# A change to a kernel

A Trainium2 kernel in raw Bass. Each change is traced through the code before it is run; then its result is given, and at the end why.

## The inputs

The reference program's inputs, by name, type and shape:

~~~text
L0_attn_a_x: float32 [8, 256, 128]
L0_attn_a_Wq: float32 [128, 128]
L0_attn_a_Wk: float32 [128, 128]
L0_attn_a_Wv: float32 [128, 128]
L0_attn_a_Wo: float32 [128, 128]
L0_attn_a_bo: float32 [128]
L0_attn_b_Wqkv: float32 [384, 128]
L0_attn_b_bqkv: float32 [384]
L0_attn_b_Wo: float32 [128, 128]
L0_attn_b_bo: float32 [128]
L0_ffn_router_w: float32 [16, 128]
L0_ffn_bias: float32 [16]
L0_ffn_gate_w: float32 [16, 128, 128]
L0_ffn_up_w: float32 [16, 128, 128]
L0_ffn_down_w: float32 [16, 128, 128]
L0_ffn_sh_gate_w: float32 [128, 256]
L0_ffn_sh_up_w: float32 [128, 256]
L0_ffn_sh_down_w: float32 [256, 128]
~~~

## The kernel

This version passes the check below. Parts that the changes do not touch are left out, as marked.

~~~python
import concourse.bass as bass
from concourse import mybir
# ... lines 3 to 9 stand in the diff
        self.rs = sem(prefix + "rs")
        self.xn = sem(prefix + "xn")
        self.xt = sem(prefix + "xt")
        self.xs = sem(prefix + "xs")
        self.xl = sem(prefix + "xl")
class AttentionSems:
    def __init__(self, sem, prefix, k):
        self.xv = sem(prefix + "xv")
        self.vm = sem(prefix + "vm")
        self.vd = sem(prefix + "vd")
        self.bo = sem(prefix + "bo")
        self.pj = sem(prefix + "pj")
        self.pv = sem(prefix + "pv")
        self.ot = sem(prefix + "ot")
        self.nt = sem(prefix + "nt")
        self.rd = sem(prefix + "rd")
        self.nm = sem(prefix + "nm")
        self.e1 = sem(prefix + "e1")
        self.ott = sem(prefix + "ott")
        self.e2 = sem(prefix + "e2")
        self.res = sem(prefix + "res")
        self.e4 = sem(prefix + "e4")
        self.th = sem(prefix + "th")
        self.e5 = sem(prefix + "e5")
        self.rv = sem(prefix + "rv")
        self.ct = sem(prefix + "ct")
        self.cb = sem(prefix + "cb")
        if k == 0:
            self.s1 = sem(prefix + "s1")
            self.rl = sem(prefix + "rl")
            self.ph = sem(prefix + "ph")
            self.kx = sem(prefix + "kx")
            self.h3 = sem(prefix + "h3")
            self.pm = sem(prefix + "pm")
            self.mk = sem(prefix + "mk")
            self.dn = sem(prefix + "dn")
        else:
            self.px = sem(prefix + "px")
            self.hp = sem(prefix + "hp")
            self.qs = sem(prefix + "qs")
            self.mt = sem(prefix + "mt")
            self.q2 = sem(prefix + "q2")
            self.s1 = [sem(prefix + "s1a"), sem(prefix + "s1b")]
            self.mx = [sem(prefix + "mxa"), sem(prefix + "mxb")]
            self.s2 = [sem(prefix + "s2a"), sem(prefix + "s2b")]
            self.ex = [sem(prefix + "exa"), sem(prefix + "exb")]
class ExpertSems:
    def __init__(self, sem, prefix):
        self.g = sem(prefix + "g")
        self.u = sem(prefix + "u")
        self.cr = sem(prefix + "cr")
        self.cl = [sem(f"{prefix}cl{i}") for i in range(CBUFS)]
        self.th = sem(prefix + "th")
        self.b = sem(prefix + "b")
        self.gg = sem(prefix + "gg")
        self.gh = sem(prefix + "gh")
        self.gl = sem(prefix + "gl")
        self.d = sem(prefix + "d")
        self.yt = sem(prefix + "yt")
        self.e1 = sem(prefix + "e1")
        self.res = sem(prefix + "res")
def hybrid_block(nc, ins, out):
# ... lines 72 to 78 left out
    P = 128
    BATCH, SEQ, DM = x_in.shape
    TOKENS = BATCH * SEQ
    TILES = TOKENS // P
    CT = 4
    CHUNK = CT * P
    CHUNKS = TILES // CT
    H = 16
    HD = DM // H
    HG = 4
    BPC = CHUNK // SEQ
    SLOTS = HG * BPC
    EXPERTS = router_w.shape[0]
    SHARED = 2
    UNITS = EXPERTS + SHARED
# ... lines 94 to 98 left out
    SOFTMAX_SCALE = float(HD) ** -0.5
# ... lines 100 to 104 left out
    with ctx:
        def sb(name, shape, dt=f32):
            return ctx.enter_context(nc.sbuf_tensor(name, shape, dt))
        def sem(name):
            return ctx.enter_context(nc.semaphore(name))
        X = sb("X", [P, TILES, DM])
        XH = sb("XH", [P, TOKENS], f32r)
        XL = sb("XL", [P, TOKENS], f32r)
        CB = sb("CB", [EXPERTS, TOKENS])
# ... lines 114 to 121 left out
        PT = sb("PT", [P, 2, 4, CHUNK])
        V = sb("V", [P, 2, CT, H, 32])
# ... lines 124 to 128 left out
        XN = sb("XN", [P, CT, DM])
        XS = sb("XS", [P, CHUNK])
        XV = sb("XV", [P, CHUNK])
# ... lines 132 to 137 left out
        WQH = sb("WQH", [P, 2, DM], f32r)
        WQL = sb("WQL", [P, 2, DM], f32r)
        WV = sb("WV", [P, 2, DM])
        WO = sb("WO", [P, 2, DM])
        RT = sb("RT", [P, EXPERTS])
        BO = sb("BO", [P, 2, DM])
        BV = sb("BV", [P, H, HD])
        RB = sb("RB", [P, EXPERTS])
        BROW = PHI[0:1, 0, 0:3 * DM]
        SROW = PQ[0:1, 0:2 * H * 32].rearrange("p (w x) -> p w x", w=2)
        MROW = PQ[0:1, 2 * H * 32:2 * H * 32 + (2 + HG) * P].rearrange("p (w x) -> p w x", w=2 + HG)
        COL = sb("COL", [P, 10 + HG])
        ident = sb("ident", [P, P])
        STT_ = sb("LNST", [P, CT, 6])
# ... lines 152 to 157 stand in the diff
        RS0 = sb("RS0", [P, TILES])
        NH = sb("NH", [P, CT])
        EPS = sb("EPS", [P, CT])
# ... lines 161 to 164 left out
        TH64 = sb("TH64", [P, TILES, EXPERTS])
        SC = sb("SC", [P, CT, EXPERTS])
# ... lines 167 to 184 left out
        C = sb("C", [P, CT, EXPERTS])
# ... lines 186 to 194 left out
        BANK = [S4[:, i, :] for i in range(4)]
        BANK += [ctx.enter_context(nc.psum_tensor(f"bank{i}", [P, 512], f32)) for i in range(4, 8)]
        S = BANK[0:4]
        OT, PJ, MT, TP = BANK[4:8]
# ... lines 199 to 212 left out
        s_pc = sem("pool_constants_done")
# ... lines 214 to 219 left out
        s_cd = sem("columns_done")
        s_wqh = sem("first_qk_high_done")
        s_wql = sem("first_qk_low_done")
# ... lines 223 to 229 stand in the diff
            return t[:, bass.ds(c * n, n)]
        def tiles(c):
            return X[:, bass.ds(c * CT, CT), :]
# ... lines 233 to 236 left out
        def product_read(eng, F, c, u):
# ... lines 238 to 241 left out
            else:
                eng.wait_ge(F.b, c * EXPERTS + u - SHARED + 1)
        def item(i):
            return i // SLOTS, (i % SLOTS) // BPC, i % BPC
# ... lines 246 to 263 stand in the diff
                    if k == 1:
                        for u in LATE_UNITS.get(n, ()):
                            unit(0, CHUNKS, u, False, True, False)
                    slot(k, n)
                for u in range(UNITS):
                    for n in LATE_SLOTS[k].get(u, ()):
                        slot(k, n)
                    unit(k, 0, u, True, False, True)
                with eng.Fori(1, CHUNKS - 1) as c:
# ... lines 273 to 280 left out
        def _(sp):
# ... lines 282 to 285 left out
            def piece(p):
                dst = stage[:, p % 2, :, :, :]
# ... lines 288 to 321 left out
            for k in range(2):
                for c in range(CHUNKS):
                    rows(k, c)
            store(CHUNKS - 1)
            sp.wait_ge(s_out, 16 * CHUNKS)
        @block.gpsimd
        def _(pool):
            pool.memset(ident[:, :], 0.0).then_inc(s_id, 1)
            pool.wait_ge(s_id, 1)
            pool.affine_select(out=ident[:, :], in_=ident[:, :], compare_op=ALU.not_equal, fill=1.0, base=0,
# ... lines 332 to 337 stand in the diff
                pool.wait_ge(LN[0].mv, c + 1)
                pool.tensor_tensor(VE0[:, c * CT:(c + 1) * CT], MV0[:, c * CT:(c + 1) * CT, 1], EPS[:, :], ALU.add)\
                    .then_inc(LN[0].ve, 1)
                pool.wait_ge(LN[0].ve, c + 1)
                pool.tensor_tensor(RS0[:, c * CT:(c + 1) * CT], VE0[:, c * CT:(c + 1) * CT], NH[:, :], ALU.pow)\
                    .then_inc(LN[0].rs, 1)
            pool.memset(V[:, :, :, :, :], 0.0)
# ... lines 345 to 347 left out
            pool.memset(MASK[:, :, :], 1.0).then_inc(s_pc, 1)
            pool.wait_ge(s_pc, 2)
            pool.memset(V[:, :, :, :, HD:HD + 1], 1.0)
            for k in (0, 2):
# ... lines 352 to 357 stand in the diff
                pool.wait_ge(L.ve, c + 1)
                pool.tensor_tensor(RS[:, :], VE[:, :], NH[:, :], ALU.pow).then_inc(L.rs, 1)
            def slot(k, n):
                A, L, Lnext = AT[k], LN[2 * k], LN[2 * k + 1]
                c, g = n // SLOTS, n % SLOTS
                cur = 0 <= n < ITEMS
                def masked_scores(i):
                    part = PT[:, i % 2, 3, 0:3 * P].rearrange("p (a b) -> p a b", a=3)[:, 0:3:2, :]
# ... lines 366 to 372 stand in the diff
                        pool.wait_ge(A.s1, 4 * (SLOTS * (c - 1) + 2 * j + 2))
                    pool.tensor_tensor(KX[:, j, :], PK, COL[:, 10 + j:11 + j].broadcast_to([P, CHUNK]),
                                       ALU.mult).then_inc(A.kx, 1)
                def split_rows(p):
                    cc, j, b = item(p)
                    pool.wait_ge(A.px, p + 1)
                    pool.tensor_tensor(HP[:, p % 2, :], PHI[:, p % 2, :], COL[:, 8 + b:9 + b].broadcast_to([P, CHUNK]),
                                       ALU.mult).then_inc(A.hp, 1)
                    pool.wait_ge(A.hp, p + 1)
                    if cc:
                        pool.wait_ge(A.s2[1], 2 * (SLOTS * (cc - 1) + 2 * j + 2))
                    elif p == 2:
                        pool.wait_ge(FF[0].d, UNITS * CHUNKS)
                    pool.tensor_tensor((KS if b else QS)[:, j, :], PHI[:, p % 2, :],
                                       HP[:, p % 2, :].bitcast(f32), ALU.subtract).then_inc(A.qs, 1)
# ... lines 388 to 402 stand in the diff
                    if c:
                        pool.wait_ge(A.vm, c)
                    pool.tensor_tensor(XV[:, :], ch(XH, c, CHUNK).bitcast(f32), ch(XL, c, CHUNK).bitcast(f32),
                                       ALU.add).then_inc(A.xv, 1)
                if cur and g == 6:
                    if k == 0 and c == 0:
# ... lines 409 to 417 stand in the diff
            def unit(k, c, u, cur, prev, more):
                F = FF[k]
                n = c * UNITS + u
                if cur if u >= 1 else prev:
                    pool.wait_ge(F.gh, n)
                    if u >= 4 or prev:
# ... lines 424 to 432 stand in the diff
            layers(pool, slot, unit)
        @block.scalar
        def _(act):
# ... lines 436 to 438 left out
            act.dma_start(nat[0:EXPERTS, 8, :], router_w).then_inc(s_nat, 16)
# ... lines 440 to 466 left out
            def slot(k, n):
                A, L, Lnext = AT[k], LN[2 * k], LN[2 * k + 1]
                c, g = n // SLOTS, n % SLOTS
                def features(w):
                    bank = MT if w else PJ
                    act.wait_ge(A.pj, 2 * c + w + 1)
                    if c:
                        act.wait_ge(A.ph, 2 * c + w - 1)
                    act.activation(PHI[:, w, :], bank[:, :], ACT.Exp)
                    act.activation(bank[:, :], bank[:, :], ACT.Relu).then_inc(A.rl, 1)
# ... lines 477 to 483 left out
                def rows(p):
                    cc, j, b = item(p)
# ... lines 486 to 490 left out
                def probabilities(x, i):
# ... lines 492 to 496 left out
                    if i >= 2:
                        act.wait_ge(A.pv, i - 1)
                    act.activation(PT[:, i % 2, 2 * x:2 * x + 2, :], S4[:, 2 * x:2 * x + 2, :], ACT.Exp,
                                   scale=SOFTMAX_SCALE).then_inc(A.ex[x], 1)
                def output():
                    q = (n - 6) // 2
                    if n % 2 == 0 and 0 <= q < PAIRS:
                        act.wait_ge(A.pv, 2 * q + 2)
                        if q:
                            act.wait_ge(A.nt, q)
                        act.activation(OTS[:, :], OT[:, :], ACT.Copy).then_inc(A.ot, 1)
                if k == 0 and n in PIECE_SLOTS:
                    p = PIECE_SLOTS.index(n)
# ... lines 510 to 539 stand in the diff
                if cur:
                    act.wait_ge(F.g, n + 1)
                    if u < SHARED and prev:
                        product_read(act, F, c - 1, u)
                    if u == 0 and not prev:
                        act.wait_ge(A.pv, ITEMS - 1)
                    act.activation(TH[:, u, :] if u < SHARED else G[u % 3][:, :], G[u % 3][:, :], ACT.Silu).then_inc(F.th, 1)
                if cur if u >= 1 else prev:
                    act.wait_ge(F.gg, n)
                    if u >= 4 or prev:
                        act.wait_ge(F.d, n - 3)
                    act.activation(GH[:, (u - 1) % 3, :], GG[:, (u - 1) % 3, :], ACT.Copy).then_inc(F.gh, 1)
# ... lines 552 to 558 stand in the diff
                    act.activation(ch(CB, c + 1, CHUNK), TP[0:EXPERTS, :], ACT.Copy).then_inc(A.cb, 1)
            layers(act, slot, unit)
        @block.tensor
        def _(pe):
            def three(out, wh, wl, vh, vl, start=True, stop=True):
                pe.matmul(out, wh, vh, start=start, stop=False)
                pe.matmul(out, wh, vl, start=False, stop=False)
                return pe.matmul(out, wl, vh, start=False, stop=stop)
# ... lines 567 to 570 left out
            pe.transpose(BANK[3][:, 0:EXPERTS], nat[0:EXPERTS, 8, :], ident[0:EXPERTS, 0:EXPERTS]).then_inc(s_wt, 1)
# ... lines 572 to 586 left out
            for w in range(2 + HG):
                i = pe.matmul(BANK[2][:, 24 + w:25 + w], MROW[:, w, :], ident[0:1, 0:1], start=True, stop=True)
            i.then_inc(s_col, 1)
            for c in range(1, CHUNKS):
# ... lines 591 to 593 left out
                    pe.wait_ge(s_wqh, 1)
                first_turn(c)
            pe.wait_ge(s_wql, 1)
# ... lines 597 to 608 stand in the diff
                    pe.wait_ge(A.kx, HG * cc + j + 1)
                    if i == 0:
                        pe.wait_ge(s_w1, 1)
                        pe.wait_ge(s_cd, 1)
                        pe.wait_ge(L.xl, CHUNKS)
# ... lines 614 to 622 left out
                def projection(p):
                    cc, j, b = item(p)
                    if p % SLOTS == 0:
                        pe.wait_ge(L.xl, cc + 1)
                    if p == 0:
                        pe.wait_ge(s_qkl, 1)
# ... lines 629 to 634 stand in the diff
                    if not 0 <= i < ITEMS:
                        return
                    cc, j, b = item(i)
# ... lines 638 to 641 left out
                    elif i == 1:
# ... lines 643 to 650 left out
                def maxima(i):
                    if not 0 <= i < ITEMS:
                        return
                    for x in range(2):
                        pe.wait_ge(A.mx[x], i + 1)
                    if i:
                        pe.wait_ge(A.q2, i)
                    else:
                        pe.wait_ge(FF[0].yt, CHUNKS)
                    for t in range(2):
                        m = pe.transpose(MT[:, P * t:P * (t + 1)], MEXP[:, i % 2, t, :], ident[:, :])
                    m.then_inc(A.mt, 1)
                def scores_less_maxima(x, i):
                    if not 0 <= i < ITEMS:
                        return
                    cc, j, b = item(i)
# ... lines 667 to 678 left out
                def values_product(i):
                    if not 0 <= i < ITEMS:
                        return
                    cc, j, b = item(i)
# ... lines 683 to 692 left out
                    for kt in range(2):
                        q0 = kt * P if k == 0 else 0
                        for h in range(4):
                            src = PT[:, i % 2, h, SEQ * kt:SEQ * (kt + 1) - q0]
                            m = pe.matmul(OT[32 * h:32 * (h + 1), SEQ * b + q0:SEQ * (b + 1)],
                                          V[:, cc % 2, 2 * b + kt, HG * h + j if k == 0 else HG * j + h, :], src,
                                          start=(kt == 0), stop=(kt == 1), skip_group_check=True)
                    m.then_inc(A.pv, 1)
                def output_turn():
                    q = (n - 7) // 2
                    if n % 2 == 0 or not 0 <= q < PAIRS:
                        return
# ... lines 705 to 746 stand in the diff
                        for t in range(CT):
# ... lines 748 to 796 stand in the diff
                n = c * UNITS + u
                if cur:
                    if u == 0:
                        pe.wait_ge(L.xl, c + 1)
                    if u == 0 and not prev:
                        if k == 0:
                            pe.wait_ge(A.mk, ITEMS)
                            pe.wait_ge(A.h3, ITEMS)
                            pe.wait_ge(s_wl, PIECES)
                        else:
                            pe.wait_ge(A.ex[0], ITEMS)
# ... lines 808 to 813 stand in the diff
                            pe.wait_ge(A.px, ITEMS)
                    vh, vl = ch(XH, c, CHUNK), ch(XL, c, CHUNK)
                    w = weights_of(u)
                    if u >= 3 or prev:
                        pe.wait_ge(F.gg, n - 2)
                    three(G[u % 3][:, :], WH[:, w, 0, :], WL[:, w, 0, :], vh, vl).then_inc(F.g, 1)
                    if u >= 3 or prev:
                        product_read(pe, F, c, u - 3)
                    three(U[u % 3][:, :], WH[:, w, 1, :], WL[:, w, 1, :], vh, vl).then_inc(F.u, 1)
                if cur if u >= 3 else prev:
                    du = (u - 3) % UNITS
                    w = weights_of(du)
                    pe.wait_ge(F.gl, n - 2)
                    if du == 0 and prev:
                        pe.wait_ge(F.yt, c)
                    if du == 0 and not prev and k == 1:
                        pe.wait_ge(A.q2, ITEMS)
                    three(Y[:, :], WH[:, w, 2, :], WL[:, w, 2, :], GH[:, du % 3, :], GL[:, du % 3, :],
                          start=(du == 0), stop=(du == UNITS - 1)).then_inc(F.d, 1)
                if prev and u == 4:
                    pe.wait_ge(F.yt, c)
# ... lines 835 to 853 stand in the diff
            dve.memset(SROW[:, :, :], 0.0)
            dve.memset(MROW[:, :, :], 0.0).then_inc(s_row2s, 1)
            dve.wait_ge(s_row2s, 1)
            srow = SROW[:, :, :].rearrange("p w (h c) -> p w h c", h=H)
            mrow = MROW[:, :, :].rearrange("p w (h c) -> p w h c", h=4)
            brow = BROW[:, :].rearrange("p (h c) -> p h c", h=H)
            dve.memset(srow[:, 1, :, 3 * HD:3 * HD + 1], -1.0)
            dve.memset(mrow[:, 0, :, 2 * HD:3 * HD], 1.0)
            dve.memset(mrow[:, 1, :, HD:2 * HD], 1.0)
            for j in range(HG):
                dve.memset(mrow[:, 2 + j, :, HD * j:HD * (j + 1)], 1.0)
            def norm_stats(L, c):
                dve.memset(junk[:, :], 0.0)
                for t in range(CT):
                    i = dve.bn_stats(out=STT_[:, t, :], in_=X[:, bass.ds(c * CT + t, 1), :].rearrange("p a d -> p (a d)"))
                i.then_inc(L.st, 1)
# ... lines 870 to 884 left out
            def norm_apply(L, c, part=range(CT)):
                dve.wait_ge(L.mv, c + 1)
                dve.wait_ge(L.rs, c + 1)
                for t in part:
                    i = dve.tensor_scalar(XN[:, t, :], X[:, bass.ds(c * CT + t, 1), :].rearrange("p a d -> p (a d)"),
                                          MV[:, t, 0:1], RS[:, t:t + 1], ALU.subtract, ALU.mult)
                i.then_inc(L.xn, 1)
# ... lines 892 to 913 left out
            def first_low_half(c):
                dve.wait_ge(LN[0].xs, c + 1)
                part = slice(c * CHUNK, (c + 1) * CHUNK)
# ... lines 917 to 944 left out
            def route(A, c, part):
# ... lines 946 to 1022 left out
            def slot(k, n):
                A, L, Lnext = AT[k], LN[2 * k], LN[2 * k + 1]
# ... lines 1025 to 1035 left out
                def features(w):
                    dve.wait_ge(A.rl, 2 * c + w + 1)
                    if w and c:
                        dve.wait_ge(A.kx, HG * c)
                    dve.scalar_tensor_tensor(out=PK if w else ch(PQ, c, CHUNK), in0=PHI[:, w, :], scalar=1.0,
                                             in1=(MT if w else PJ)[:, :], op0=ALU.min, op1=ALU.add).then_inc(A.ph, 1)
                def maxima(x, i):
                    if not 0 <= i < ITEMS:
                        return
                    dve.wait_ge(A.s1[x], 2 * i + 2)
                    if i >= 2:
                        dve.wait_ge(A.mt, i - 1)
                    top = MEXP[:, i % 2, :, :].rearrange("p t (h c) -> p h t c", h=4)[:, 2 * x:2 * x + 2, :, 3 * HD]
                    dve.tensor_reduce(top, S4[:, 2 * x:2 * x + 2, :].rearrange("p h (t k) -> p h t k", t=2),
                                      AX.X, ALU.max).then_inc(A.mx[x], 1)
                def queries_with_maxima(i):
                    if not 0 <= i < ITEMS:
                        return
                    cc, j, b = item(i)
# ... lines 1055 to 1057 left out
                    dve.tensor_tensor(Q2[:, i % 2, :], MT[:, 0:SEQ], QS[:, j, SEQ * b:SEQ * (b + 1)].bitcast(f32),
                                      ALU.add).then_inc(A.q2, 1)
                def values():
# ... lines 1061 to 1075 stand in the diff
                        return
                    cc, j = q // HG, q % HG
                    o = TP[:, :].rearrange("p (t h c) -> p t h c", t=CT, h=4)
                    dve.wait_ge(A.nt, q + 1)
                    if k == 0:
                        dve.tensor_scalar(DEN[:, :, :], o[:, :, :, HD], DEN_EPS, None, ALU.add).then_inc(A.dn, 1)
                        dve.wait_ge(A.dn, q + 1)
                        dve.reciprocal(RDEN[:, :, :], DEN[:, :, :]).then_inc(A.rd, 1)
                    else:
                        dve.reciprocal(RDEN[:, :, :], o[:, :, :, HD]).then_inc(A.rd, 1)
                    dve.wait_ge(A.rd, q + 1)
                    if j == 0 and cc:
                        dve.wait_ge(A.e1, cc)
                    if k == 0:
                        tok = OTOK[:, :, :].rearrange("p t (h j c) -> p t h j c", h=4, j=HG)[:, :, :, j, :]
                    else:
                        tok = OTOK[:, :, 32 * j:32 * (j + 1)].rearrange("p t (h c) -> p t h c", h=4)
                    dve.tensor_tensor(tok, o[:, :, :, 0:HD], RDEN[:, :, :].unsqueeze(3).broadcast_to([P, CT, 4, HD]),
                                      ALU.mult).then_inc(A.nm, 1)
                def residual():
                    dve.wait_ge(A.e2, c - 1)
# ... lines 1097 to 1129 stand in the diff
                n = c * UNITS + u
                if cur:
                    ab, gg = AB[:, u % 2, :], GG[:, u % 3, :]
                    if u < SHARED:
                        dve.wait_ge(F.th, n + 1)
                        dve.wait_ge(F.u, n + 1)
                        if prev:
                            dve.wait_ge(F.gl, n - 2)
                        elif u == 0:
                            dve.wait_ge(AT[k].pv, ITEMS)
                        dve.tensor_tensor(gg, TH[:, u, :], U[u % 3][:, :], ALU.mult).then_inc(F.gg, 1)
                    else:
                        e = u - SHARED
                        dve.wait_ge(F.cl[e % CBUFS], 16 * (c * (EXPERTS // CBUFS) + e // CBUFS + 1))
                        dve.wait_ge(F.u, n + 1)
                        dve.tensor_tensor(ab, CS[:, e % CBUFS, :], U[u % 3][:, :], ALU.mult).then_inc(F.b, 1)
                        dve.wait_ge(F.th, n + 1)
                        dve.wait_ge(F.b, c * EXPERTS + e + 1)
                        if u >= 3 or prev:
                            dve.wait_ge(F.gl, n - 2)
                        dve.tensor_tensor(gg, ab, G[u % 3][:, :], ALU.mult).then_inc(F.gg, 1)
                if prev and u == 5:
                    dve.wait_ge(F.e1, c)
                    dve.tensor_tensor(tiles(c - 1).rearrange("p a d -> p (a d)"), TP[:, :],
# ... lines 1154 to 1160 stand in the diff
                if more:
                    for part in ROUTE_AT[prev].get(u, ()):
                        route(AT[k], c + 1, part)
# ... lines 1164 to 1184 left out
~~~

## The check

Each version is built for the chip and then run in the instruction-level simulator with its race detector on. The run must end, and the outputs must be finite and agree with the reference within bounds. A version can fail by a data race, a semaphore race, a deadlock, NaN or inf, wrong values, a read of memory that it has not written, or a refusal by the build. The simulator fills memory that was never written with NaN and refuses most reads of bytes that still belong to an earlier tile.

## Change 1, to the kernel above

~~~diff
--- before.py
+++ after.py
@@ -3,7 +3,9 @@
 from contextlib import ExitStack
 CBUFS = 4
 class NormSems:
-    def __init__(self, sem, prefix):
+    def __init__(self, sem, prefix, shifted):
+        if shifted:
+            self.nb = sem(prefix + "nb")
         self.st = sem(prefix + "st")
         self.mv = sem(prefix + "mv")
         self.ve = sem(prefix + "ve")
@@ -152,6 +154,9 @@
         MV = sb("MV", [P, CT, 2])
         VE = sb("VE", [P, CT])
         RS = sb("RS", [P, CT])
+        RM = sb("RM", [P, CT])
+        NB = sb("NB", [P, CT])
+        NEG = sb("NEG", [P, CT])
         ST0 = sb("ST0", [P, TILES, 6])
         MV0 = sb("MV0", [P, TILES, 2])
         VE0 = sb("VE0", [P, TILES])
@@ -223,7 +228,7 @@
         s_qkh = sem("qk_high_done")
         s_qkl = sem("qk_low_done")
         s_out = sem("stored")
-        LN = [NormSems(sem, f"ln{k}_") for k in range(4)]
+        LN = [NormSems(sem, f"ln{k}_", k % 2) for k in range(4)]
         AT = [AttentionSems(sem, f"at{k}_", k) for k in range(2)]
         FF = [ExpertSems(sem, f"ff{k}_") for k in range(2)]
         def ch(t, c, n):
@@ -246,18 +251,23 @@
         ITEMS = SLOTS * CHUNKS
         PAIRS = ITEMS // 2
         PIECE_SLOTS = [5, 7, 13, 15, 21, 23]
-        ROUTE_SLOTS = {SLOTS * 3 + p: p for p in range(8)}
-        WEIGHTS_SLOT = 33
-        FIRST_SLOT = [0, -1]
+        ROUTE_SLOTS = [{24: (0,), 25: (1,), 26: (2,), 27: (3,), 28: (4,), 29: (5,), 30: (6,), 31: (7,)},
+                       {27: (0,), 28: (1,), 29: (2,), 30: (3,), 31: (4,), 32: (5,), 33: (6, 7)}]
+        WEIGHTS_SLOT = [32, 34]
+        ROUTER_SLOT = [22, 26]
+        FIRST_SLOT = [0, -2]
         UNIT_SLOT = [35, 36]
-        LATE_SLOTS = [{1: (35, 36), 2: (37,), 3: (38,), 4: (39,), 5: (40,), 6: (41,), 7: (42,), 8: (43,), 9: (44,)},
-                      {1: (36,), 2: (37,), 3: (38,), 4: (39,), 5: (40,), 6: (41,), 7: (42,), 8: (43,), 9: (44,)}]
-        LATE_UNITS = {-1: (0, 1, 2), 1: (3, 4, 5), 2: (6, 7), 3: (8, 9), 4: (10, 11), 5: (12, 13), 6: (14,), 7: (15,)}
+        LATE_SLOTS = [{1: (35, 36), 2: (37,), 3: (38, 39), 4: (40,), 5: (41,), 6: (42,), 7: (43,), 8: (44,), 9: (45,),
+                       10: (46,)},
+                      {1: (36,), 2: (37,), 3: (38, 39), 4: (40,), 5: (41, 42), 6: (43,), 7: (44,),
+                       8: (45, 46, 47, 48, 49), 10: (50,)}]
+        LATE_UNITS = {-2: (0, 1, 2), -1: (3,), 0: (4, 5), 1: (6, 7), 2: (8, 9, 10), 3: (11, 12), 4: (13, 14, 15),
+                      5: (16,), 6: (17,)}
         ROUTE_AT = {False: {0: (0,), 1: (1,), 2: (2,), 3: (3,), 4: (4,), 6: (5,), 8: (6,), 9: (7,)},
-                    True: {0: (0, 1), 1: (2,), 2: (3,), 3: (4,), 4: (5,), 6: (6, 7)}}
-        WEIGHTS_UNIT = {False: 13, True: 8}
-        STATS_AT = {7: (0, 1), 8: (2, 3)}
-        APPLY_AT = {11: (0, 1), 12: (2, 3)}
+                    True: {0: (0,), 1: (1,), 2: (2,), 4: (3,), 6: (4,), 7: (5,), 8: (6, 7)}}
+        WEIGHTS_UNIT = {False: 13, True: 10}
+        STATS_AT = {9: (0, 1), 10: (2, 3)}
+        APPLY_AT = {13: (0, 1), 14: (2, 3)}
         def layers(eng, slot, unit):
             for k in range(2):
                 for n in range(FIRST_SLOT[k], UNIT_SLOT[k]):
@@ -332,6 +342,7 @@
                                pattern=[[-1, P]], channel_multiplier=1).then_inc(s_id, 1)
             pool.memset(NH[:, :], -0.5)
             pool.memset(EPS[:, :], LN_EPS)
+            pool.memset(NEG[:, :], -1.0)
             pool.memset(QKR, 0.0).then_inc(s_pc, 1)
             pool.wait_ge(s_pc, 1)
             for c in range(CHUNKS):
@@ -352,6 +363,12 @@
                 i = pool.affine_select(out=MASK[:, k, :], in_=MASK[:, k, :], compare_op=ALU.is_ge, fill=0.0, base=0,
                                        pattern=[[1, P]], channel_multiplier=-1)
             i.then_inc(s_pc, 1)
+            def scale_and_shift(L, c):
+                norm_pool(L, c)
+                pool.wait_ge(L.rs, c + 1)
+                pool.tensor_tensor(RM[:, :], MV[:, :, 0], RS[:, :], ALU.mult).then_inc(L.nb, 1)
+                pool.wait_ge(L.nb, 2 * c + 1)
+                pool.tensor_tensor(NB[:, :], RM[:, :], NEG[:, :], ALU.mult).then_inc(L.nb, 1)
             def norm_pool(L, c):
                 pool.wait_ge(L.mv, c + 1)
                 pool.tensor_tensor(VE[:, :], MV[:, :, 1], EPS[:, :], ALU.add).then_inc(L.ve, 1)
@@ -366,7 +383,7 @@
                     pool.wait_ge(A.h3, i + 1)
                     pool.tensor_tensor(part, part, MASK[:, 0:3:2, :], ALU.mult).then_inc(A.pm, 1)
                 def head_keys(j):
-                    if n == 1:
+                    if n == 2:
                         pool.wait_ge(s_cd, 1)
                     pool.wait_ge(A.ph, 2 * c + 2)
                     if c:
@@ -388,15 +405,15 @@
                 if k == 0:
                     if 0 <= n - 3 < ITEMS:
                         masked_scores(n - 3)
-                    if cur and 1 <= g <= HG:
-                        head_keys(g - 1)
+                    if cur and 2 <= g < 2 + HG:
+                        head_keys(g - 2)
                     if n in PIECE_SLOTS:
                         p = PIECE_SLOTS.index(n)
                         part = slice(UPP * p, UPP * (p + 1))
                         pool.wait_ge(s_wh, p + 1)
                         pool.tensor_tensor(flat(WL[:, part, :, :]), flat(stage[:, p % 2, :, :, :]),
                                            flat(WH[:, part, :, :]).bitcast(f32), ALU.subtract).then_inc(s_wl, 1)
-                elif n + 1 < ITEMS:
+                elif 0 <= n + 1 < ITEMS:
                     split_rows(n + 1)
                 if cur and g == 0:
                     pool.wait_ge(L.xl, c + 1)
@@ -409,9 +426,9 @@
                         pool.wait_ge(s_bc, 16 * 4)
                     pool.tensor_tensor(tiles(c), tiles(c), BO[:, k, :].unsqueeze(1).broadcast_to([P, CT, DM]),
                                        ALU.add).then_inc(A.bo, 1)
-                if n >= 17 and g == 1:
-                    norm_pool(Lnext, c - 2)
-                if n >= 19 and g == 3:
+                if n >= 18 and g == 2 and c - 2 < CHUNKS:
+                    scale_and_shift(Lnext, c - 2)
+                if n >= 21 and g == 5 and c - 2 < CHUNKS:
                     pool.wait_ge(Lnext.xs, c - 1)
                     pool.tensor_tensor(ch(XL, c - 2, CHUNK), XS[:, :], ch(XH, c - 2, CHUNK).bitcast(f32),
                                        ALU.subtract).then_inc(Lnext.xl, 1)
@@ -424,9 +441,9 @@
                         pool.wait_ge(F.d, n - 3)
                     pool.tensor_tensor(GL[:, (u - 1) % 3, :], GG[:, (u - 1) % 3, :],
                                        GH[:, (u - 1) % 3, :].bitcast(f32), ALU.subtract).then_inc(F.gl, 1)
-                if prev and u == 10 and k == 0:
+                if prev and u == 12 and k == 0:
                     norm_pool(LN[2], c - 1)
-                if prev and u == 15 and k == 0:
+                if prev and u == 17 and k == 0:
                     pool.wait_ge(LN[2].xs, c)
                     pool.tensor_tensor(ch(XL, c - 1, CHUNK), XS[:, :], ch(XH, c - 1, CHUNK).bitcast(f32),
                                        ALU.subtract).then_inc(LN[2].xl, 1)
@@ -510,30 +527,45 @@
                     act.wait_ge(s_raw[p], 16 * (6 if p == PIECES - 1 else 3))
                     act.activation(flat(WH[:, UPP * p:UPP * (p + 1), :, :]), flat(stage[:, p % 2, :, :, :]),
                                    ACT.Copy).then_inc(s_wh, 1)
-                if n == WEIGHTS_SLOT + 1:
+                if n == WEIGHTS_SLOT[k] + 1:
                     act.wait_ge(A.e5, 1)
-                    act.activation(CB[:, 0:CHUNK], TP[0:EXPERTS, :], ACT.Copy).then_inc(A.cb, 1)
+                    act.activation(CB[:, 0:CHUNK], PJ[0:EXPERTS, :], ACT.Copy).then_inc(A.cb, 1)
                 if k == 0:
+                    output()
                     if n < ITEMS and g < 2:
                         features(g)
                     if 0 <= n - 3 < ITEMS:
                         last_head(n - 3)
-                    output()
+                    if n < ITEMS and g == 2:
+                        act.wait_ge(A.vm, c + 1)
+                        if c >= 2:
+                            act.wait_ge(A.pv, SLOTS * (c - 1))
+                        if c == 0:
+                            act.wait_ge(s_pc, 3)
+                        act.activation(V[:, c % 2, :, :, 0:HD], PJ[:, :].rearrange("p (t h c) -> p t h c", t=CT, h=H),
+                                       ACT.Copy).then_inc(A.vd, 1)
                 else:
                     probabilities(1, n - 4)
                     output()
-                    if n + 1 < ITEMS:
+                    if 0 <= n + 1 < ITEMS:
                         rows(n + 1)
                     probabilities(0, n - 3)
-                if n >= 14 and g == 6:
+                if n >= 14 and g == 6 and c - 1 < CHUNKS:
                     act.wait_ge(A.e1, c)
                     act.activation(OTT[:, :], TP[:, :], ACT.Copy).then_inc(A.ott, 1)
-                if n >= 18 and g == 2:
+                if n >= 19 and g == 3 and c - 2 < CHUNKS:
+                    act.wait_ge(Lnext.nb, 2 * (c - 1))
+                    for t in range(CT):
+                        i = act.activation(XN[:, t, :], X[:, (c - 2) * CT + t, :], ACT.Identity,
+                                           bias=NB[:, t:t + 1], scale=RS[:, t:t + 1])
+                    i.then_inc(Lnext.xn, 1)
+                if n >= 20 and g == 4 and c - 2 < CHUNKS:
                     halves(Lnext, c - 2)
-                if n >= 20 and g == 4:
-                    act.wait_ge(A.e4, c - 1)
-                    act.activation(TH64[:, (c - 2) * CT:(c - 1) * CT, :].rearrange("p a b -> p (a b)"),
-                                   TP[:, 0:CT * EXPERTS], ACT.Tanh, scale=0.5).then_inc(A.th, 1)
+                if n >= ROUTER_SLOT[k] and g == ROUTER_SLOT[k] % SLOTS:
+                    r = (n - ROUTER_SLOT[k]) // SLOTS
+                    act.wait_ge(A.e4, r + 1)
+                    act.activation(TH64[:, r * CT:(r + 1) * CT, :].rearrange("p a b -> p (a b)"),
+                                   (TP if k else MT)[:, 0:CT * EXPERTS], ACT.Tanh, scale=0.5).then_inc(A.th, 1)
             def unit(k, c, u, cur, prev, more):
                 F, A = FF[k], AT[k]
                 n = c * UNITS + u
@@ -552,7 +584,7 @@
                 if prev and u == 2:
                     act.wait_ge(F.d, UNITS * c)
                     act.activation(OTT[:, :], Y[:, :], ACT.Copy).then_inc(F.yt, 1)
-                if prev and u == 14 and k == 0:
+                if prev and u == 16 and k == 0:
                     halves(LN[2], c - 1)
                 if more and u == WEIGHTS_UNIT[prev] + 1:
                     act.wait_ge(A.e5, c + 2)
@@ -597,12 +629,16 @@
             def slot(k, n):
                 A, L, Lnext = AT[k], LN[2 * k], LN[2 * k + 1]
                 c, g = n // SLOTS, n % SLOTS
-                def features():
-                    pe.wait_ge(L.xl, c + 1)
-                    if c:
-                        pe.wait_ge(A.ph, 2 * c)
-                    for w, bank in enumerate((PJ, MT)):
-                        three(bank[:, :], WQH[:, w, :], WQL[:, w, :], ch(XH, c, CHUNK), ch(XL, c, CHUNK)).then_inc(A.pj, 1)
+                def features(w, cc):
+                    pe.wait_ge(L.xl, cc + 1)
+                    if cc and w == 0:
+                        pe.wait_ge(A.vd, cc)
+                    if cc and w == 1:
+                        pe.wait_ge(A.ph, 2 * cc)
+                    if cc >= 3 and w == 1:
+                        pe.wait_ge(A.th, cc - 2)
+                    three((MT if w else PJ)[:, :], WQH[:, w, :], WQL[:, w, :], ch(XH, cc, CHUNK), ch(XL, cc, CHUNK))\
+                        .then_inc(A.pj, 1)
                 def products(i):
                     cc, j, b = item(i)
                     k0, q0 = SEQ * b, cc * CHUNK + SEQ * b
@@ -629,6 +665,8 @@
                         pe.wait_ge(FF[0].gg, UNITS * CHUNKS)
                     else:
                         pe.wait_ge(A.px, p)
+                    if p % SLOTS == 3:
+                        pe.wait_ge(A.vd, cc + 1)
                     w = slice(P * j, P * (j + 1))
                     three(PJ[:, :], QKH[:, b, w], QKL[:, b, w], ch(XH, cc, CHUNK), ch(XL, cc, CHUNK)).then_inc(A.pj, 1)
                 def scores(x, i):
@@ -705,42 +743,40 @@
                     pe.wait_ge(A.ot, q + 1)
                     if q:
                         pe.wait_ge(A.nm, q)
-                    if n == 7:
-                        pe.wait_ge(A.vd, 1)
-                        if k == 1:
-                            pe.wait_ge(LN[2].xs, CHUNKS)
+                    elif k == 1:
+                        pe.wait_ge(LN[2].xs, CHUNKS)
                     if g == 7 and c:
                         pe.wait_ge(A.ott, c)
-                    if n == 9:
-                        pe.wait_ge(A.vd, 1)
                     if g == 1 and c >= 2:
                         pe.wait_ge(A.res, c - 1)
-                    if g == 3:
-                        if c >= 2:
-                            pe.wait_ge(Lnext.xs, c - 1)
-                        else:
-                            pe.wait_ge(A.vd, c + 1)
+                    if g == 3 and c >= 3 and k == 1:
+                        pe.wait_ge(A.th, c - 2)
                     if g == 5 and c >= 2:
-                        pe.wait_ge(A.th, c - 1)
+                        pe.wait_ge(Lnext.xs, c - 1)
                     for t in range(CT):
                         m = pe.transpose(TP[:, P * t:P * (t + 1)], OTS[:, P * t:P * (t + 1)], ident[:, :])
                     m.then_inc(A.nt, 1)
                 def values():
                     pe.wait_ge(A.xv, c + 1)
-                    if c:
-                        pe.wait_ge(A.nm, 4 * c - 2)
-                    elif k == 1:
-                        pe.wait_ge(FF[0].res, CHUNKS)
+                    if k == 0:
+                        pe.wait_ge(A.ph, 2 * c + 1)
+                    else:
+                        pe.wait_ge(A.px, n + 2)
                     for t in range(CT):
-                        m = pe.matmul(TP[:, P * t:P * (t + 1)], XV[:, P * t:P * (t + 1)], WV[:, k, :], start=True, stop=True)
+                        m = pe.matmul(PJ[:, P * t:P * (t + 1)], XV[:, P * t:P * (t + 1)], WV[:, k, :], start=True, stop=True)
                     m.then_inc(A.vm, 1)
+                def router(bank):
+                    for t in range(CT):
+                        m = pe.matmul(bank[:, EXPERTS * t:EXPERTS * (t + 1)], XS[:, P * t:P * (t + 1)], RT[:, :],
+                                      start=True, stop=True)
+                    m.then_inc(A.e4, 1)
                 def side_steps():
-                    if n >= 14 and g == 6:
+                    if n >= 14 and g == 6 and c - 1 < CHUNKS:
                         pe.wait_ge(A.nm, HG * c)
                         for t in range(CT):
                             m = pe.transpose(TP[:, P * t:P * (t + 1)], OTOK[:, t, :], ident[:, :])
                         m.then_inc(A.e1, 1)
-                    if n >= 16 and g == 0:
+                    if n >= 16 and g == 0 and c - 2 < CHUNKS:
                         pe.wait_ge(A.ott, c - 1)
                         if c <= CHUNKS:
                             pe.wait_ge(A.nm, HG * (c - 1) + 1)
@@ -748,49 +784,65 @@
                             m = pe.matmul(TP[:, P * t:P * (t + 1)], OTT[:, P * t:P * (t + 1)], WO[:, k, :],
                                           start=True, stop=True)
                         m.then_inc(A.e2, 1)
-                    if n >= 18 and g == 2:
+                    if n >= 20 and g == 4 and c - 2 < CHUNKS:
                         pe.wait_ge(Lnext.xn, c - 1)
-                        if c < CHUNKS:
-                            pe.wait_ge(A.vd, c + 1)
-                        elif c == CHUNKS:
-                            pe.wait_ge(A.cb, 1)
+                        if c <= CHUNKS:
+                            pe.wait_ge(A.nm, HG * (c - 1) + 3)
+                        elif k == 0:
+                            pe.wait_ge(A.res, CHUNKS)
+                        else:
+                            pe.wait_ge(A.th, CHUNKS - 1)
                         turn(Lnext, c - 2)
-                    if n >= 20 and g == 4:
+                    if k == 0 and n >= 22 and g == 6:
                         pe.wait_ge(Lnext.xs, c - 1)
+                        if c < CHUNKS + 1:
+                            pe.wait_ge(A.ph, 2 * min(c + 1, CHUNKS))
+                        router(MT)
+                    if k == 1 and n >= 26 and g == 2:
+                        pe.wait_ge(Lnext.xs, c - 2)
                         if c <= CHUNKS:
-                            pe.wait_ge(A.nm, (n - 7) // 2 + 1)
-                        for t in range(CT):
-                            m = pe.matmul(TP[:, EXPERTS * t:EXPERTS * (t + 1)], XS[:, P * t:P * (t + 1)], RT[:, :],
-                                          start=True, stop=True)
-                        m.then_inc(A.e4, 1)
+                            pe.wait_ge(A.nm, HG * (c - 1) + 2)
+                        elif c == CHUNKS + 1:
+                            pe.wait_ge(A.res, CHUNKS)
+                        router(TP)
                 if k == 0:
-                    if g == 0 and n < ITEMS:
-                        features()
+                    if n == 0:
+                        features(0, 0)
+                        features(1, 0)
                     if 0 <= n - 3 < ITEMS:
                         products(n - 3)
                     output_turn()
+                    side_steps()
+                    if g == 2 and n < ITEMS:
+                        values()
                     values_product(n - 4)
-                    side_steps()
+                    if g == 7 and c + 1 < CHUNKS:
+                        features(0, c + 1)
+                    if g == 0 and 0 < c < CHUNKS:
+                        features(1, c)
                 else:
                     scores(0, n - 2)
                     scores_less_maxima(1, n - 4)
                     maxima(n - 3)
-                    if n + 1 < ITEMS:
-                        projection(n + 1)
                     output_turn()
+                    side_steps()
+                    if g == 1 and 0 <= n < ITEMS:
+                        values()
                     scores(1, n - 2)
                     scores_less_maxima(0, n - 3)
                     values_product(n - 4)
-                    side_steps()
-                if g == 1 and 0 <= n < ITEMS:
-                    values()
-                if n == WEIGHTS_SLOT:
-                    pe.wait_ge(A.nm, (n - 7) // 2 + 1)
-                    routing_weights(A, 0)
-            def routing_weights(A, c):
+                    if n + 2 < ITEMS:
+                        projection(n + 2)
+                if n == WEIGHTS_SLOT[k]:
+                    if k == 0:
+                        pe.wait_ge(A.vd, CHUNKS)
+                    else:
+                        pe.wait_ge(A.px, ITEMS)
+                    routing_weights(A, 0, PJ)
+            def routing_weights(A, c, bank):
                 pe.wait_ge(A.ct, c + 1)
                 for t in range(CT):
-                    i = pe.transpose(TP[0:EXPERTS, P * t:P * (t + 1)], C[:, t, :], ident[:, :])
+                    i = pe.transpose(bank[0:EXPERTS, P * t:P * (t + 1)], C[:, t, :], ident[:, :])
                 i.then_inc(A.e5, 1)
             def unit(k, c, u, cur, prev, more):
                 F, A, L = FF[k], AT[k], LN[2 * k + 1]
@@ -808,6 +860,7 @@
                             pe.wait_ge(A.ex[1], ITEMS)
                     if u == 2 and not prev:
                         pe.wait_ge(A.ot, PAIRS)
+                        pe.wait_ge(A.cb, 1)
                         if k == 0:
                             pe.wait_ge(A.ph, 2 * CHUNKS)
                         else:
@@ -835,19 +888,17 @@
                     for t in range(CT):
                         i = pe.transpose(TP[:, P * t:P * (t + 1)], OTT[:, P * t:P * (t + 1)], ident[:, :])
                     i.then_inc(F.e1, 1)
-                if prev and u == 13 and k == 0:
+                if prev and u == 15 and k == 0:
                     pe.wait_ge(LN[2].xn, 2 * c)
                     if more:
                         pe.wait_ge(A.cb, c + 2)
-                    if not cur:
-                        pe.wait_ge(AT[1].vd, 1)
                     turn(LN[2], c - 1)
                 if more and u == WEIGHTS_UNIT[prev]:
                     if prev:
                         pe.wait_ge(F.res, c)
                     else:
                         pe.wait_ge(A.th, CHUNKS)
-                    routing_weights(A, c + 1)
+                    routing_weights(A, c + 1, TP)
             layers(pe, slot, unit)
         @block.vector
         def _(dve):
@@ -1061,15 +1112,8 @@
                     dve.wait_ge(A.vm, c + 1)
                     if c >= 2:
                         dve.wait_ge(A.pv, SLOTS * (c - 1))
-                    if k == 0 and c == 0:
-                        dve.wait_ge(s_pc, 3)
-                    dst = V[:, c % 2, :, :, 0:HD]
-                    src = TP[:, :].rearrange("p (t h c) -> p t h c", t=CT, h=H)
-                    if k == 0:
-                        dve.tensor_copy(dst, src).then_inc(A.vd, 1)
-                    else:
-                        dve.tensor_tensor(dst, src, BV[:, :, :].unsqueeze(1).broadcast_to([P, CT, H, HD]),
-                                          ALU.add).then_inc(A.vd, 1)
+                    dve.tensor_tensor(V[:, c % 2, :, :, 0:HD], PJ[:, :].rearrange("p (t h c) -> p t h c", t=CT, h=H),
+                                      BV[:, :, :].unsqueeze(1).broadcast_to([P, CT, H, HD]), ALU.add).then_inc(A.vd, 1)
                 def normalised():
                     q = (n - 7) // 2
                     if n % 2 == 0 or not 0 <= q < PAIRS:
@@ -1097,33 +1141,29 @@
                     dve.wait_ge(A.bo, c - 1)
                     rows = tiles(c - 2).rearrange("p a d -> p (a d)")
                     dve.tensor_tensor(rows, TP[:, :], rows, ALU.add).then_inc(A.res, 1)
-                    dve.wait_ge(A.res, c - 1)
-                    norm_stats(Lnext, c - 2)
                 def side_steps():
-                    if n >= 16 and g == 0:
+                    if n >= 16 and g == 0 and c - 2 < CHUNKS:
                         residual()
-                    if n >= 17 and g == 1:
+                    if n >= 18 and g == 2 and c - 2 < CHUNKS:
+                        dve.wait_ge(A.res, c - 1)
+                        norm_stats(Lnext, c - 2)
                         norm_aggregate(Lnext, c - 2)
-                    if n >= 18 and g == 2:
-                        norm_apply(Lnext, c - 2)
-                    if n in ROUTE_SLOTS:
-                        route(A, 0, ROUTE_SLOTS[n])
+                    for part in ROUTE_SLOTS[k].get(n, ()):
+                        route(A, 0, part)
                 if k == 0:
                     if 0 <= n - 3 < ITEMS:
                         masked_scores(n - 3)
+                    normalised()
                     if n < ITEMS and g < 2:
                         features(g)
-                    if g == 2 and n < ITEMS:
-                        values()
-                    normalised()
                     side_steps()
                 else:
                     maxima(0, n - 2)
                     queries_with_maxima(n - 3)
-                    if g == 2 and 0 <= n < ITEMS:
+                    maxima(1, n - 2)
+                    normalised()
+                    if g == 1 and 0 <= n < ITEMS:
                         values()
-                    normalised()
-                    maxima(1, n - 2)
                     side_steps()
             def unit(k, c, u, cur, prev, more):
                 F = FF[k]
@@ -1154,7 +1194,7 @@
                                       tiles(c - 1).rearrange("p a d -> p (a d)"), ALU.add).then_inc(F.res, 1)
                 if k == 0 and prev and u in STATS_AT:
                     norm_stats_of(LN[2], c - 1, STATS_AT[u])
-                if k == 0 and prev and u == 9:
+                if k == 0 and prev and u == 11:
                     norm_aggregate(LN[2], c - 1, 2)
                 if k == 0 and prev and u in APPLY_AT:
                     norm_apply(LN[2], c - 1, APPLY_AT[u])
~~~

### Trace

1. Hunks in order.
   - NormSems gains `nb` for odd k, that is LN[1] and LN[3].
   - RM, NB and NEG are added, each [128, 4] fp32 in SBUF.
   - The schedule tables change: FIRST_SLOT[1] = -2, per-layer ROUTE_SLOTS, WEIGHTS_SLOT = [32, 34], ROUTER_SLOT = [22, 26], LATE_SLOTS, LATE_UNITS, ROUTE_AT, WEIGHTS_UNIT, STATS_AT, APPLY_AT.
   - Pool: NEG memset, `scale_and_shift` (RM, NB), head_keys one slot later, norm and XL steps later.
   - Act: routing weights copied from PJ, V copy for k=0 from PJ, normalisation through Identity with bias NB and scale RS, tanh from MT (k=0) or TP (k=1).
   - PE: features split in two, values into PJ, router into MT or TP, turn at g==4, projection two ahead, routing_weights into PJ.
   - DVE: V only for k=1, statistics moved to g==2, apply removed from slots.

2. Constants. CHUNK is 512. `cc` times SLOTS and the old `SLOTS * 3 + p` covering 24 to 31 fit SLOTS = 8. PIECE_SLOTS, UNIT_SLOT 35 and the four routers are consistent with CHUNKS = 4, ITEMS = 32, PAIRS = 16.

3. New names. NEG is memset before s_pc and read by the same engine's multiply. Pool instructions touch the same 128 partitions, each core its own 16, and `pool.wait_ge(s_pc, 1)` follows. RM is waited through nb 2c+1, and NB reaches act through `act.wait_ge(Lnext.nb, 2 * (c - 1))`: at n=19, c=2, the value is 2, and Pool gave 1 and 2 at n=18. All are SBUF operands, which Pool can access.

4. k=0 PJ sharing. PE n=0 issues features(0,0) and features(1,0), pj 1 and 2. At n=2 values waits ph 1, the DVE read of PJ. Act copies V after vm 1 and gives vd 1. At n=7 features(0,1) waits vd 1, pj becomes 3; at n=8 features(1,1) gives 4. Act waits 2c+w+1 = 3 and 4. At n=23 features(0,3) waits vd 3, which act n=18 gives. The order holds.

5. Routing weights in PJ, k=0, n=32: PE waits vd 4 (act n=26), act copies at n=33 with cb 1, and unit u==2 now has `pe.wait_ge(A.cb, 1)`. That closes PJ.

6. k=1 start. n=-2 issues projection(0), n=0 projection(2). At n=1 values waits px 3; act does rows(2) at n=1. projection(3) waits vd 1, and DVE values at n=1 needs only vm 1. At n=9, DVE values stands behind maxima(1,7), which needs scores(1,7); PE issues that before projection(11), which waits vd 2. No cycle appears.

7. The LN chain, k=0: residual n=16, statistics n=18, apply n=19, turn n=20 waiting nm 7 (normalised q=6 at n=19), halves n=20, output_turn n=21 waits xs 1 before it reuses TP. Closed.

8. Router bank for k=0: `router(MT)` runs at `n >= 22 and g == 6`, so n = 22, 30, 38, 46. First trip: c=2, waits xs 1 and ph 6. Act gives th 1 from MT; `features(1, 3)` at n=24 waits `A.th, cc - 2` = 1. Good. n=30: ph 8, so the last features have left MT. n=38: its write needs the n=30 tanh finished; xs 3 comes from act's halves at n=36, behind that tanh in act's strict FIFO.

9. Who else holds MT after n=35? Slots 38 and 46 now run inside the units: `3: (38, 39)` and `10: (46,)`. The G/U/Y definitions are left out, but the waits show the bank. In PE's `maxima` the first write of MT waits `FF[0].yt, CHUNKS`, and yt is act's copy out of Y. Before the first Y product of layer 1, PE waits `A.q2, ITEMS`, and q2 is the DVE read of `MT[:, 0:SEQ]`. Units 0 and 1 wait for the readers of S, unit 2 for ot (OT) and ph/px/cb (PJ). TP is written by `F.e1` transposes at u==4 while Y is open from u==3. Hence Y lies in MT.

10. Is act's tanh of slot 38 ordered before Y's first product? PE runs slot 38: router(MT), e4 becomes 3. Slot 39 has g==7 and output_turn has q=16, not below 16, so PE waits on nothing relevant there. Unit(0, 0, 3) then has n=3: `F.gg, n - 2` = 1, product_read for unit 0, `F.gl, n - 2` = 1, then `three(Y[:, :], ...)` with start=True. gl 1 comes from Pool in unit 1, after gh 1, which act issued in unit 1, before slot 38. The q2 wait is for `k == 1` only; the `du == 0 and prev` wait does not apply. Product_read's hidden line concerns unit 0's read, also earlier work. No printed wait names th 3: the only later ones are `A.th, CHUNKS` at WEIGHTS_UNIT, u=13.

    So act reads `MT[:, 0:CT * EXPERTS]` while PE may write all of MT. The Trainium skill (PSUM) states that engines are unsynchronised and that a TensorE write against a ScalarE read in one bank × quadrant is a collision, with nothing arbitrating. This is a race.

11. Slot 46 is worse. Y's group is open from u=3 (du=0) to du=UNITS-1 in the next chunk. Before unit 10, units 3 to 9 have added du 0 to 6. Router at n=46, c=5, waits only xs 4 (`c < CHUNKS + 1` is false) and writes MT with start=True. By the PSUM page a first matmul also clears the written-bits of the whole bank on those quadrants. The partial sums of du 0 to 6 are lost, since the next Y product overwrites where bits are clear. Act's tanh for th 4 again reads MT unordered with unit 10's Y product.

12. Remaining: k=1 routers use TP, at n=26 waiting nm 10 and with output_turn at n=27 waiting th 1. Layer 1's late slots 42 and 50 also use TP, not Y. The printed lines show no fault there.

13. Weighing. Layer 0's late routers share a bank with Y. The unordered tanh read against the Y product at unit 3 comes first in program order, and no wait excludes it on any schedule; the overwritten sum at slot 46 is certain but comes later. The race detector should meet the MT conflict first. Forecast: a data race on the MT bank.

Verdict before the run: it fails with a data race (chance of passing: 5 in 100).

### Result

The version failed with a data race.

~~~text
PsumBankConflict: PSUM bank conflict (core 0): Activation READ(bank6) and the earlier PE WRITE(bank6) both use PSUM bank 6, partitions 0-31, and nothing orders them: the earlier instruction is PE instruction #738 and engine Activation is only synchronized with PE instructions through #729.
Prior Instruction I-3640 :  PE Matmult out=[dt.float32@bank6_set:[[512, 128], [1, 512]]] in=[dt.float32r@QS_set+512:[[2048, 128], [1, 512]], dt.float32r@WL_set+6400:[[6912, 128], [1, 128]]] start_tensor_calc=False stop_tensor_calc=False tile_size=(128, 128) tile_position=(0, 0)  update:S[ff0_d]++1
Current Instruction I-1517 : ACT Activation wait:S[at0_e4]>=3 out=[dt.float32@TH64_set+128:[[256, 128], [1, 64]]] in=[dt.float32@bank6_set:[[512, 128], [1, 64]], 0, 0.5, 0] func=ActivationFunctionType.Tanh  update:S[at0_th]++1
~~~

## Trying a fix

Step 10 found it: bank6 is MT, PE #738 is a Y product raising ff0_d, and the Activation is slot 38's tanh, waiting at0_e4 >= 3. Y must wait for th 3; step 11's slot 46 must leave MT, and TP is free after xs 4.

~~~diff
--- before.py
+++ after.py
@@ -566,5 +566,6 @@
                     act.wait_ge(A.e4, r + 1)
                     act.activation(TH64[:, r * CT:(r + 1) * CT, :].rearrange("p a b -> p (a b)"),
-                                   (TP if k else MT)[:, 0:CT * EXPERTS], ACT.Tanh, scale=0.5).then_inc(A.th, 1)
+                                   (TP if k or r == CHUNKS - 1 else MT)[:, 0:CT * EXPERTS],
+                                   ACT.Tanh, scale=0.5).then_inc(A.th, 1)
             def unit(k, c, u, cur, prev, more):
                 F, A = FF[k], AT[k]
@@ -798,5 +799,5 @@
                         if c < CHUNKS + 1:
                             pe.wait_ge(A.ph, 2 * min(c + 1, CHUNKS))
-                        router(MT)
+                        router(MT if c <= CHUNKS else TP)
                     if k == 1 and n >= 26 and g == 2:
                         pe.wait_ge(Lnext.xs, c - 2)
@@ -880,4 +881,6 @@
                     if du == 0 and prev:
                         pe.wait_ge(F.yt, c)
+                    if du == 0 and not prev and k == 0:
+                        pe.wait_ge(A.th, CHUNKS - 1)
                     if du == 0 and not prev and k == 1:
                         pe.wait_ge(A.q2, ITEMS)
~~~

The third tanh now precedes Y's first product; act reaches it in slot 38, before unit 3, so the wait closes no cycle. The fourth router writes TP after xs 4, and routing_weights in unit 13 already waits for th 4 before reusing TP. Both engines pick TP at n = 46, where c is 5 and r is 3. The remaining risk is a fault in later units or layer 1 that the first stop hid. Chance of passing: 85 in 100.

The patched version passed the check.

The pass confirms that the check finds no fault once both edits are in. The patch cures the race, though the patched version was not run on a chip. It gives up the overlap of the third tanh with PE's work from unit 3's first Y product on, and MT for the fourth router. The TP move was tested only together with the wait. That xs 4 frees TP rests on left-out lines of `halves`.

## Why change 1 failed

The deciding rule, that two engines on one PSUM bank and quadrant need an order between them, stands in the message and on the Trainium skill's PSUM page. Before the change the router used TP, a different bank from Y. A chip would be harmed when the Y product overwrites what the router wrote before the tanh reads it, and also when the accesses overlap: for overlap that page measures `PSUM_COLLISION` and wrong reads for TensorE writes against ScalarE reads.

The trace in hindsight. The forecast of a data race was right. Steps 9 and 10 decided it: Y in MT, and no wait between the slot-38 tanh and unit 3's first Y product.

Step 9 inferred Y's bank because its definition is left out, and the message settles that. Step 10 relied on product_read's hidden line concerning only earlier work, and the race agrees.

Step 11's second fault recounts: n=46 gives c=5, so the ph wait is skipped, and du 0 to 6 are already summed when `start=True` clears the bank's bits. The failing run did not reach it, and no run tested it alone. The patched version does not have it, because `MT if c <= CHUNKS else TP` selects TP there.

To carry over. When a step is moved to another PSUM bank and some of its trips run inside a later phase, list every name that shares that bank in that phase. For each trip, find the wait or chain of waits that orders its reader and the next writer, and check that no matmul with `start=True` falls while an accumulation group is open in the same bank and quadrant.
